# A change to a kernel

A Trainium2 kernel in raw Bass. Each change is traced through the code before it is run; then its result is given, and at the end why.

## The inputs

The reference program's inputs, by name, type and shape:

~~~text
dense_ctx: float32 [512, 16]
ids: int32 [512, 39]
tbl_0: float32 [1000, 16]
tbl_1: float32 [12500, 16]
tbl_2: float32 [1000, 16]
tbl_3: float32 [12500, 16]
tbl_4: float32 [12500, 16]
tbl_5: float32 [12500, 16]
tbl_6: float32 [125000, 16]
tbl_7: float32 [1250, 16]
tbl_8: float32 [125000, 16]
tbl_9: float32 [12500, 16]
tbl_10: float32 [1250, 16]
tbl_11: float32 [12500, 16]
tbl_12: float32 [125000, 16]
tbl_13: float32 [12500, 16]
tbl_14: float32 [1000, 16]
tbl_15: float32 [125000, 16]
tbl_16: float32 [125000, 16]
tbl_17: float32 [1000, 16]
tbl_18: float32 [1250, 16]
tbl_19: float32 [1250, 16]
tbl_20: float32 [125000, 16]
tbl_21: float32 [1000, 16]
tbl_22: float32 [125000, 16]
tbl_23: float32 [12500, 16]
tbl_24: float32 [125000, 16]
tbl_25: float32 [12500, 16]
tbl_26: float32 [1250, 16]
tbl_27: float32 [12500, 16]
tbl_28: float32 [12500, 16]
tbl_29: float32 [1000, 16]
tbl_30: float32 [1000, 16]
tbl_31: float32 [12500, 16]
tbl_32: float32 [125000, 16]
tbl_33: float32 [1000, 16]
tbl_34: float32 [1000, 16]
tbl_35: float32 [12500, 16]
tbl_36: float32 [1250, 16]
tbl_37: float32 [12500, 16]
tbl_38: float32 [125000, 16]
W_top1: float32 [272, 512]
b_top1: float32 [512]
W_top2: float32 [512, 256]
b_top2: float32 [256]
W_top3: float32 [256, 1]
L0_rec_W0: float32 [1521, 128]
L0_rec_W1: float32 [4992, 128]
~~~

## The kernel

This version passes the check below. Parts that the changes do not touch are left out, as marked.

~~~python
from contextlib import ExitStack
import concourse.bass as bass
from concourse import mybir
F32 = mybir.dt.float32
F32R = mybir.dt.float32r
BF16 = mybir.dt.bfloat16
F16 = mybir.dt.float16
I32 = mybir.dt.int32
ALU = mybir.AluOpType
ACT = mybir.ActivationFunctionType
P = 128
B, NF, D, O = 512, 39, 16, 128
CTX, H1, H2 = 16, 512, 256
TILE = 128
TILES = B // TILE
PAIRS = NF * (NF + 1) // 2
KT = -(-PAIRS // P)
REM = PAIRS - (KT - 1) * P
LEAP = 32
R = 3 * NF
COLS = 512
GROUPS = TILE * D // COLS
GB = COLS // D
BB = P // D
SUB = GB // BB
HALVES = 2
HB = BB // HALVES
HP = P // HALVES
MX = NF + 1
SELS = KT + 1
GS = TILES * GROUPS
M1, M2 = H1 // P, H2 // P
STEP = KT
BACK = STEP - 1
ROWS0 = 2 * NF
TURNED = R + BACK
EARLY = 32
CHUNKS = 4
NR = 9
NL = 2
NE = 2
CH = GS * CHUNKS
LOOK_P = 125
LOOK_T = 2
LOOK_S = 8
MID_S = 10
PARTS = 3
UNREAD = 8
def tiles_of(i):
    return (0,) if i == 0 else (2 * i - 1, 2 * i)
def right_index(c):
    return c // CHUNKS * (CHUNKS - 1) + max(c % CHUNKS - 1, 0)
def right_chunk(rc):
    return rc // (CHUNKS - 1) * CHUNKS + 1 + rc % (CHUNKS - 1)
def turns_first(q):
    return q % GROUPS == GROUPS - 1 and q < GS - 1
L2_SHARE = 6
def layer2_part(c):
    t, i = c // (GROUPS * CHUNKS) - 1, c % (GROUPS * CHUNKS) - (CHUNKS + 1)
    if t < 0 or t == TILES - 1 or i < 0:
        return None
    m0 = i * L2_SHARE
    return (t, m0, min(m0 + L2_SHARE, NF)) if m0 < NF else None
def mlp_tile(q):
    return q // GROUPS - 1 if q % GROUPS == GROUPS - 1 and q >= GROUPS else None
def turn_entries():
    tile = [[("tile", t, b) for b in range(4)] for t in range(TILES)]
    e = [[("e", q, 0)] for q in range(GS)]
    z = [[("z", q, j) for j in range(SUB)] for q in range(GS)]
    out = tile[0]
    for q in range(GS):
        out = out + (tile[q // GROUPS + 1] if turns_first(q) else []) + (z[q - 1] if q else []) + e[q]
    return out + z[GS - 1]
def field(m):
    return (m - BACK) % NF
def cin_tower(nc, A, out):
    ctx = ExitStack()
    with ctx:
        def sb(name, shape, dt=F32):
            return ctx.enter_context(nc.sbuf_tensor(name, shape, dt))
        def sem(name):
            return ctx.enter_context(nc.semaphore(name))
        def windows(ap, offset, *dims):
            return bass.AP(ap.tensor, ap.offset + offset, [ap.ap[0]] + [list(d) for d in dims])
# ... lines 85 to 87 left out
        looked = [look + mid, look]
        def in_banks(t):
            ends = [0, NL1, NL1 + NM][:len(looked) - t + 1]
            cuts = sorted(set(range(0, ends[-1], 4)) | set(ends))
            return [(n0 // 4, n0 % 4 * TILE, n0, n1) for n0, n1 in zip(cuts, cuts[1:])]
        def gathered(t, f0, f1):
            return sum(1 for f in range(f0, f1) if t >= LOOK_T or f not in looked[t])
        ident = sb("ident", [P, P])
# ... lines 96 to 105 left out
        wt1_ctx = sb("wt1_ctx", [CTX, H1])
        wt2 = sb("wt2", [P, M1, H2])
        wt3 = sb("wt3", [P, M2])
        b1 = sb("b1", [P, M1])
        b2 = sb("b2", [P, M2])
        ctx_t = sb("ctx_t", [CTX, B])
        ids = sb("ids", [P, TILES, NF], I32)
        emb = sb("emb", [P, NE, NF * D])
        ext = sb("ext", [P, D, TURNED])
        turned_room = [sb(f"turned{p}", [P, GROUPS, COLS]) for p in range(2)]
        turned = [there[0:TURNED, :, :] for there in turned_room]
        left = [sb(f"left{p}", [R, COLS]) for p in range(NL)]
        prod0 = [sb(f"prod0{p}", [ROWS0, COLS]) for p in range(2)]
        right_all = sb("right", [P, NR * 2, COLS])
        right = [right_all[:, 2 * p:2 * p + 2, :] for p in range(NR)]
        x1_sb = [sb(f"x1_sb{p}", [P, SUB, O]) for p in range(2)]
        diag = [sb(f"diag{p}", [P, SUB, HB, MX]) for p in range(2)]
        z_all = sb("z_sb", [P, 2, MX, TILE])
        z_sb = [z_all[:, p] for p in range(2)]
# ... lines 125 to 140 left out
        from_ctx = sb("from_ctx", [P, M1, B])
# ... lines 142 to 159 left out
        w0_parts = sb("w0_parts", [P, KT, 2, O], F32R)
        place_all = sb("place", [P, 3, STEP * R], F32R)
        place = [place_all[:, p, :] for p in range(3)]
        bank = [ctx.enter_context(nc.psum_tensor(f"bank{n}", [P, 512], F32)) for n in range(8)]
        ps_x = bank[0:2]
        ps_turn = bank[2:5]
        ps_mlp = bank[5]
        ps_left = bank[6:8]
        ps_place = [bank[n][0:R, :].rearrange("r (k h o) -> r k h o", k=2, o=O) for n in range(4)]
        ps_look_ids = bank[4:8]
        ps_look = bank[4:6]
        ps_mid = bank[6]
        ps_fields = bank[0]
        ps_ctx = bank[1]
        ps_last1 = [bank[n][:, 0:TILE] for n in (6, 7, 0, 1)]
        ps_last2 = bank[2:2 + M2]
        ps_last_y = bank[4]
        turn_order = turn_entries()
        def turn_bank(*entry):
            return ps_turn[turn_order.index(entry) % 3]
        def x_bank(q):
            return ps_x[q % 2]
        s_ids = sem("s_ids")
        s_look_tbl = sem("s_look_tbl")
# ... lines 184 to 197 left out
        s_look_ids_sb = sem("s_look_ids_sb")
        s_look_hot = sem("s_look_hot")
        s_look = sem("s_look")
        s_look_emb = sem("s_look_emb")
# ... lines 202 to 205 left out
        s_ctx_in = sem("s_ctx_in")
# ... lines 207 to 215 left out
        s_ones = sem("s_ones")
        s_gather_early = [sem(f"s_gather_early{t}") for t in range(TILES)]
        s_gather = [sem(f"s_gather{t}") for t in range(TILES)]
        s_ext = sem("s_ext")
        s_turn = sem("s_turn")
        s_turned_a = sem("s_turned_a")
        s_turned_d = sem("s_turned_d")
        s_left_in = [sem(f"s_left_in{p}") for p in range(NL)]
        s_right_in = [sem(f"s_right_in{p}") for p in range(NR)]
        s_left_ps = sem("s_left_ps")
        s_shift = sem("s_shift")
        s_left_first = sem("s_left_first")
        s_prod = sem("s_prod")
        s_l1 = sem("s_l1")
        s_x1 = sem("s_x1")
        s_m = sem("s_m")
        s_diag = sem("s_diag")
        s_z = sem("s_z")
        s_z_sb = sem("s_z_sb")
        s_r2 = sem("s_r2")
        s_r2_sb = sem("s_r2_sb")
        s_ctx = sem("s_ctx")
        s_from_ctx = sem("s_from_ctx")
# ... lines 239 to 244 left out
        s_y_sb = sem("s_y_sb")
# ... lines 246 to 248 left out
        def _(sp):
            sp.dma_start(ids[:, :, :], A["ids"].rearrange("(t p) f -> p t f", p=P)).then_inc(s_ids, 16)
            sp.dma_start(ident[:, :], A["ident"]).then_inc(s_ident, 16)
            sp.dma_start(sel[:, :, :], A["sel"][0:NF, :, :].bitcast(BF16)).then_inc(s_sel, 16)
            sp.dma_start(w0, A["w0"].rearrange("p k o -> p (k o)")).then_inc(s_w0, 16)
            sp.dma_start(w0_mirror, A["w0_mirror"].rearrange("p k o -> p (k o)")).then_inc(s_w0, 16)
            for n, f in enumerate(look):
                sp.dma_start(look_tbl[:, n, :, :], A[f"tbl_{f}"].rearrange("(p s) d -> p s d", s=LOOK_S)).then_inc(s_look_tbl, 16)
            for n, f in enumerate(mid):
                sp.dma_start(mid_tbl[:, n, :, :], A[f"tbl_{f}"].rearrange("(p s) d -> p s d", s=MID_S)).then_inc(s_mid_tbl, 16)
            sp.dma_start(wt1_ctx[:, :], A["wt1_ctx"]).then_inc(s_ctx_in, 16)
            sp.dma_start(ctx_t[:, :], A["ctx_t"]).then_inc(s_ctx_in, 16)
            sp.dma_start(b1[:, :], A["b1"]).then_inc(s_ctx_in, 16)
            sp.dma_start(w1[:, :, :], A["w1"]).then_inc(s_w1, 16)
            sp.dma_start(wt1[:, :, :], A["wt1"]).then_inc(s_wt, 16)
            sp.dma_start(wt2[:, :, :], A["wt2"]).then_inc(s_wt, 16)
            sp.dma_start(wt3[:, :], A["wt3"]).then_inc(s_wt, 16)
            sp.dma_start(b2[:, :], A["b2"]).then_inc(s_wt, 16)
            def load_left(q):
                t, g = divmod(q, GROUPS)
                if q > NL:
                    sp.wait_ge(s_left_ps, q - NL)
                for i in range(3):
                    sp.dma_start(left[q % NL][i * NF:(i + 1) * NF, :],
                                 turned[t % 2][BACK + STEP * i:BACK + STEP * i + NF, g, :],
                                 ).then_inc(s_left_in[q % NL], 16)
            def load_right(c):
                q, i = divmod(c, CHUNKS)
                t, g = divmod(q, GROUPS)
                rc = right_index(c)
                if rc >= NR:
                    sp.wait_ge(s_l1, right_chunk(rc - NR) + 1)
                for n, k in enumerate(tiles_of(i)):
                    sp.dma_start(right[rc % NR][0:R, n, :], turned[t % 2][k:k + R, g, :]).then_inc(s_right_in[rc % NR], 16)
            for q in range(GS):
                if q % GROUPS == 0:
                    sp.wait_ge(s_turned_a, 2 * (q // GROUPS + 1))
                    sp.wait_ge(s_turned_d, 2 * (q // GROUPS + 1))
                if q > 0:
                    load_left(q)
                for i in range(1, CHUNKS):
                    load_right(q * CHUNKS + i)
            sp.wait_ge(s_y_sb, TILES)
            sp.dma_start(out.rearrange("b o -> o b"), y_sb[:, :]).then_inc(s_out, 16)
            sp.wait_ge(s_out, 16)
        @block.gpsimd
        def _(pool):
            nc.gpsimd.iota(number_i[:, :], pattern=[[0, 1]], base=0, channel_multiplier=1).then_inc(s_look_first, 1)
            nc.gpsimd.iota(look_first[:, 0:1], pattern=[[0, 1]], base=0, channel_multiplier=LOOK_S).then_inc(s_look_first, 1)
            nc.gpsimd.iota(look_first[:, 1:2], pattern=[[0, 1]], base=0, channel_multiplier=MID_S).then_inc(s_look_first, 1)
            nc.gpsimd.iota(places_i, pattern=[[1, STEP * R]], base=0, channel_multiplier=0).then_inc(s_places, 1)
            pool.wait_ge(s_ids, 16)
            for t in range(TILES):
                if t >= NE:
                    pool.wait_ge(s_ext, 3 * (t - NE + 1))
                for f in range(NF):
                    if gathered(t, f, f + 1) == 0:
                        continue
                    nc.gpsimd.indirect_dma_start(
                        out=emb[:, t % NE, f * D:(f + 1) * D], out_offset=None, in_=A[f"tbl_{f}"],
                        in_offset=bass.IndirectOffsetOnAxis(ap=ids[:, t, f:f + 1], axis=0),
                    ).then_inc(s_gather_early[t] if f < EARLY else s_gather[t], 16)
        def take_turned(copy, t, b):
            return copy(turned[t % 2][:, :, :].rearrange("r g (j d b) -> r d (g j) b", d=D, b=HB)[:, b * 4:(b + 1) * 4, :, :],
                        turn_bank("tile", t, b)[0:TURNED, :].rearrange("r (d n b) -> r d n b", d=4, b=HB))
        @block.scalar
        def _(act):
            def extend(t, f0, f1):
                fields = emb[:, t % NE, :].rearrange("p (f d) -> p d f", d=D)
                thrice = ext[:, :, BACK:TURNED].rearrange("p d (i f) -> p i d f", i=3)
                nc.scalar.copy(thrice[:, :, :, f0:f1], fields[:, :, f0:f1].unsqueeze(1).to_broadcast([P, 3, D, f1 - f0]),
                               ).then_inc(s_ext, 1)
            def extend_early(t):
                if t:
                    act.wait_ge(s_turn, 4 * t)
                if t < LOOK_T:
                    act.wait_ge(s_look_emb, sum(len(looked[u]) for u in range(t + 1)))
                act.wait_ge(s_gather_early[t], 16 * gathered(t, 0, EARLY))
                extend(t, 0, EARLY)
            def extend_late(t):
                act.wait_ge(s_gather[t], 16 * gathered(t, EARLY, NF))
                extend(t, EARLY, NF)
                nc.scalar.copy(ext[:, :, 0:BACK], emb[:, t % NE, :].rearrange("p (f d) -> p d f", d=D)[:, :, NF - BACK:NF],
                               ).then_inc(s_ext, 1)
            def take_turned_a(t):
                for b in (0, 2):
                    act.wait_ge(s_turn, 4 * t + b + 1)
                    take_turned(nc.scalar.copy, t, b).then_inc(s_turned_a, 1)
            def take_left(q):
                act.wait_ge(s_left_in[q % NL], 48 * ((q + 1) // NL))
                if q >= 2:
                    act.wait_ge(s_prod, (q - 1) * CHUNKS)
                nc.scalar.copy(ps_left[q % 2][0:R, :], left[q % NL][0:R, :]).then_inc(s_left_ps, 1)
            def take_x1(q):
                act.wait_ge(s_l1, (q + 1) * CHUNKS)
                nc.scalar.copy(x1_sb[q % 2][:, :, :],
                               x_bank(q)[:, :].rearrange("p (j o) -> p j o", j=SUB)).then_inc(s_x1, 1)
            def take_z(q, j):
                act.wait_ge(s_z, q * SUB + j + 1)
                t, g = divmod(q, GROUPS)
                n, h = divmod(j, HALVES)
                b0 = g * GB + n * 2 * BB
                nc.scalar.copy(z_sb[t % 2][:, :, b0:b0 + 2 * BB].rearrange("n m (i h b) -> n h i b m", i=2, h=HALVES)[:, h],
                               turn_bank("z", q, j)[:, 0:BB * MX].rearrange("n (i b m) -> n i b m", i=2, m=MX)).then_inc(s_z_sb, 1)
            def take_r2(t):
                act.wait_ge(s_r2, t + 1)
                nc.scalar.copy(r2_sb[:, :], ps_mlp[:, 0:TILE]).then_inc(s_r2_sb, 1)
            def take_h1(t):
                act.wait_ge(s_h1_sum, t + 1)
                nc.scalar.activation(h1_sb[:, :, :], h1_sum[:, :, :], ACT.Relu).then_inc(s_h1_sb, 1)
            def take_h2(t):
                act.wait_ge(s_h2, t + 1)
                for m in range(M2):
                    last = nc.scalar.activation(h2_sb[:, m, :], ps_mlp[:, m * TILE:(m + 1) * TILE], ACT.Relu,
                                                bias=b2[:, m:m + 1])
                last.then_inc(s_h2_sb, 1)
            def take_y(t):
                act.wait_ge(s_y, t + 1)
                nc.scalar.copy(y_sb[:, t * TILE:(t + 1) * TILE], ps_mlp[0:1, 0:TILE]).then_inc(s_y_sb, 1)
# ... lines 368 to 386 left out
            act.wait_ge(s_mid_tbl, 16 * NM)
            nc.scalar.copy(mid_parts[:, :, :, 0, :], mid_tbl[:, :, :, :]).then_inc(s_mid_part, 1)
            act.wait_ge(s_mid_rest, 1)
            nc.scalar.copy(mid_parts[:, :, :, 1, :], mid_tbl[:, :, :, :]).then_inc(s_mid_part, 1)
            act.wait_ge(s_placed, KT)
            for n, ps in enumerate(ps_place):
                k0, k1 = 2 * n, min(2 * n + 2, KT)
                nc.scalar.copy(wr[:, k0:k1, :], ps[:, 0:k1 - k0, 0, :]).then_inc(s_wr_a, 1)
            extend_early(0)
            extend_late(0)
            take_turned_a(0)
            act.wait_ge(s_ctx_in, 16 * 3)
            act.wait_ge(s_wt, 16 * 4)
            for q in range(GS):
                for i in range(CHUNKS):
                    c = q * CHUNKS + i
                    before = layer2_part(c - 1) if c else None
                    if before and before[2] == NF:
                        take_r2(before[0])
                    if i == 0 and turns_first(q):
                        extend_late(q // GROUPS + 1)
                    if q > 0 and i == 0:
                        take_x1(q - 1)
                    if i == 0 and turns_first(q):
                        take_turned_a(q // GROUPS + 1)
                    if q > 0 and mlp_tile(q - 1) is not None and i == 0:
                        take_h2(mlp_tile(q - 1))
                    if q == 0:
                        act.wait_ge(s_ctx, i + 1)
                        nc.scalar.activation(from_ctx[:, i, :], ps_ctx[:, :], ACT.Identity,
                                             bias=b1[:, i:i + 1]).then_inc(s_from_ctx, 1)
                    if i == 1 and q < GS - 1:
                        take_left(q + 1)
                    if q > 0 and 1 <= i < 3:
                        take_z(q - 1, 2 * i - 2)
                        take_z(q - 1, 2 * i - 1)
                    if q > 0 and mlp_tile(q - 1) is not None and i == 2:
                        take_y(mlp_tile(q - 1))
                    if mlp_tile(q) is not None and i == 2:
                        take_h1(mlp_tile(q))
                    if i == CHUNKS - 1 and turns_first(q + 1):
                        extend_early((q + 1) // GROUPS + 1)
            take_x1(GS - 1)
            take_h2(TILES - 2)
            take_y(TILES - 2)
            for j in range(SUB):
                take_z(GS - 1, j)
            take_r2(TILES - 1)
            for m in range(M1):
                act.wait_ge(s_h1, TILES - 1 + m + 1)
                nc.scalar.activation(h1_sb[:, m, :], ps_last1[m], ACT.Relu, bias=b1[:, m:m + 1]).then_inc(s_h1_sb, 1)
            for m in range(M2):
                act.wait_ge(s_h2, TILES - 1 + m + 1)
                nc.scalar.activation(h2_sb[:, m, :], ps_last2[m][:, 0:TILE], ACT.Relu,
                                     bias=b2[:, m:m + 1]).then_inc(s_h2_sb, 1)
# ... lines 442 to 444 left out
        def _(dve):
            def take_turned_d(t):
                for b in (1, 3):
                    dve.wait_ge(s_turn, 4 * t + b + 1)
                    take_turned(nc.vector.tensor_copy, t, b).then_inc(s_turned_d, 1)
            def multiply(c):
                if c >= CH:
                    return
                q, i = divmod(c, CHUNKS)
                t, g = divmod(q, GROUPS)
                if i == 0:
                    if q:
                        dve.wait_ge(s_left_ps, q)
                    else:
                        dve.wait_ge(s_left_first, 1)
                    if q >= 2:
                        dve.wait_ge(s_l1, (q - 2) * CHUNKS + 1)
                    nc.vector.tensor_tensor(prod0[q % 2][:, :], turned[t % 2][0:ROWS0, g, :], ps_left[q % 2][0:ROWS0, :],
                                            ALU.mult).then_inc(s_prod, 1)
                    return
                rc = right_index(c)
                dve.wait_ge(s_right_in[rc % NR], 32 * (rc // NR + 1))
                nc.vector.tensor_tensor(right[rc % NR][0:R], right[rc % NR][0:R],
                                        ps_left[q % 2][0:R, :].unsqueeze(1).to_broadcast([R, 2, COLS]),
                                        ALU.mult).then_inc(s_prod, 1)
            def spread(q, j):
                if j == 0:
                    dve.wait_ge(s_m, q + 1)
                if q >= 2:
                    dve.wait_ge(s_z, (q - 2) * SUB + j // 2 * 2 + 2)
                e_m = turn_bank("e", q, 0)[:, j * NF:(j + 1) * NF].unsqueeze(1)
                nc.vector.tensor_tensor(diag[q % 2][:, j, :, 0:NF], e_m.to_broadcast([P, HB, NF]),
                                        own[:, :].unsqueeze(2).to_broadcast([P, HB, NF]),
                                        ALU.mult).then_inc(s_diag, 1)
            def add_ctx(t):
                dve.wait_ge(s_h1, t + 1)
                dve.wait_ge(s_from_ctx, M1)
                nc.vector.tensor_tensor(h1_sum[:, :, :], ps_mlp[:, :].rearrange("p (m b) -> p m b", m=M1),
                                        from_ctx[:, :, t * TILE:(t + 1) * TILE], ALU.add).then_inc(s_h1_sum, 1)
# ... lines 484 to 486 left out
                def step(last, n):
                    last.then_inc(s_where, 1)
                    dve.wait_ge(s_where, n)
# ... lines 490 to 510 left out
            def meet(k2):
                r = P if k2 < KT - 1 else REM
                if k2 >= 3:
                    dve.wait_ge(s_placed, k2 - 2)
                nc.vector.tensor_scalar(place[k2 % 3][0:r, :], places[0:r, :], where[11][0:r, k2:k2 + 1], None,
                                        ALU.is_equal).then_inc(s_place, 1)
            def compare(t, n):
                nc.vector.tensor_scalar(look_hot[:, n, :, :], look_ids[t][:, :, :], float(n), look_first_f[:, 0:1],
                                        ALU.subtract, ALU.is_equal).then_inc(s_look_hot, 1)
            def compare_mid(n):
                nc.vector.tensor_scalar(mid_hot[:, n, :, :], mid_ids[:, :, :], float(n), look_first_f[:, 1:2],
                                        ALU.subtract, ALU.is_equal).then_inc(s_mid_hot, 1)
            def add_parts(t, ps, fields):
                for n, f in enumerate(fields):
                    nc.vector.tensor_reduce(emb[:, t, f * D:(f + 1) * D],
                                            ps[:, n * PARTS * D:(n + 1) * PARTS * D].rearrange("b (a d) -> b d a", d=D),
                                            mybir.AxisListType.X, ALU.add).then_inc(s_look_emb, 1)
            def take_look(t):
                dve.wait_ge(s_look, t + 1)
                add_parts(t, ps_look[t], look)
# ... lines 531 to 585 left out
            add_parts(0, ps_mid, mid)
            for k2 in range(4, KT):
                meet(k2)
            dve.wait_ge(s_placed, KT)
            for n, ps in enumerate(ps_place):
                k0, k1 = 2 * n, min(2 * n + 2, KT)
                dve.wait_ge(s_wr_a, n + 1)
                nc.vector.tensor_tensor(wr[:, k0:k1, :], wr[:, k0:k1, :], ps[:, 0:k1 - k0, 1, :], ALU.add).then_inc(s_wr_d, 1)
            dve.wait_ge(s_look_ids_sb, len(in_banks(0)) + len(in_banks(1)))
            for n in range(LOOK_S):
                compare(1, n)
            take_turned_d(0)
            for c in range(3):
                multiply(c)
            for q in range(GS):
                for i in range(CHUNKS):
                    c = q * CHUNKS + i
                    if q > 0 and i == 0:
                        for j in range(SUB):
                            spread(q - 1, j)
                    if i == 0 and turns_first(q):
                        take_turned_d(q // GROUPS + 1)
                    if i == 2 and mlp_tile(q) is not None:
                        add_ctx(mlp_tile(q))
                    multiply(c + 3)
                    if q == 1 and i == 3:
                        take_look(1)
            for j in range(SUB):
                spread(GS - 1, j)
        @block.tensor
        def _(pe):
            def take_turn(*entry):
                e = turn_order.index(entry)
                if e >= 3:
                    kind, n, j = turn_order[e - 3]
                    if kind == "tile":
                        pe.wait_ge(s_turned_d if j % 2 else s_turned_a, 2 * n + j // 2 + 1)
                    elif kind == "e":
                        pe.wait_ge(s_diag, (n + 1) * SUB)
                    else:
                        pe.wait_ge(s_z_sb, n * SUB + j + 1)
                return turn_bank(*entry)
            def turn_tile(t):
                for b in range(4):
                    ps = take_turn("tile", t, b)
                    if b == 0:
                        pe.wait_ge(s_ext, 3 * (t + 1))
                    for d in range(4):
                        last = nc.tensor.transpose(ps[0:TURNED, d * TILE:(d + 1) * TILE], ext[:, b * 4 + d, :], ident[:, :])
                    last.then_inc(s_turn, 1)
            def layer1(c):
                q, i = divmod(c, CHUNKS)
                x = x_bank(q)
                r = R if i else ROWS0
                if i == 0 and q == 1:
                    pe.wait_ge(s_from_ctx, M1)
                if i == 0 and q >= 2:
                    pe.wait_ge(s_x1, q - 1)
                pe.wait_ge(s_prod, c + 1)
                for n, k in enumerate(tiles_of(i)):
                    prod = right[right_index(c) % NR][0:r, n, :] if i else prod0[q % 2][:, :]
                    for j in range(SUB):
                        last = nc.tensor.matmul(x[:, j * O:(j + 1) * O], prod[:, j * P:(j + 1) * P], wr[0:r, k, :],
                                                start=(k == 0 and j == 0), stop=(k == KT - 1 and j == SUB - 1))
                last.then_inc(s_l1, 1)
            def turn_e(q):
                t, g = divmod(q, GROUPS)
                ps = take_turn("e", q, 0)
                for j in range(SUB):
                    last = nc.tensor.transpose(ps[:, j * NF:(j + 1) * NF], turned[t % 2][0:NF, g, j * P:(j + 1) * P],
                                               ident[0:NF, 0:NF])
                last.then_inc(s_m, 1)
            def interact(q, n):
                if n == 0:
                    pe.wait_ge(s_x1, q + 1)
                z = [take_turn("z", q, 2 * n + h) for h in range(HALVES)]
                for i in range(2):
                    j = 2 * n + i
                    pe.wait_ge(s_diag, q * SUB + j + 1)
                    for h in range(HALVES):
                        rows = slice(h * HP, (h + 1) * HP)
                        last = nc.tensor.matmul(z[h][:, i * HB * MX:(i + 1) * HB * MX], x1_sb[q % 2][rows, j, :],
                                                diag[q % 2][rows, j, :, :].rearrange("p b m -> p (b m)"), start=True, stop=True)
                        if i == 1:
                            last.then_inc(s_z, 1)
            def layer2(t, m0, m1):
                if m0 == 0:
                    pe.wait_ge(s_z_sb, (t + 1) * (GROUPS * SUB))
                    if t:
                        pe.wait_ge(s_y_sb, t)
                for m in range(m0, m1):
                    last = nc.tensor.matmul(ps_mlp[:, 0:TILE], w1[:, field(m), :], z_sb[t % 2][:, m, :],
                                            start=(m == 0), stop=(m == NF - 1))
                if m1 == NF:
                    last.then_inc(s_r2, 1)
            def hidden1(t):
                pe.wait_ge(s_r2_sb, t + 1)
                for m in range(M1):
                    o, w = ps_mlp[:, m * TILE:(m + 1) * TILE], slice(m * P, (m + 1) * P)
                    nc.tensor.matmul(o, wt1[:, 0, w], z_sb[t % 2][:, NF, :], start=True, stop=False)
                    last = nc.tensor.matmul(o, wt1[:, 1, w], r2_sb[:, :], start=False, stop=True)
                last.then_inc(s_h1, 1)
            def hidden2(t):
                pe.wait_ge(s_h1_sb, t + 1)
                for m in range(M2):
                    for c in range(M1):
                        last = nc.tensor.matmul(ps_mlp[:, m * TILE:(m + 1) * TILE], wt2[:, c, m * P:(m + 1) * P],
                                                h1_sb[:, c, :], start=(c == 0), stop=(c == M1 - 1))
                last.then_inc(s_h2, 1)
            def output(t):
                pe.wait_ge(s_h2_sb, t + 1)
                for c in range(M2):
                    last = nc.tensor.matmul(ps_mlp[0:1, 0:TILE], wt3[:, c:c + 1], h2_sb[:, c, :],
                                            start=(c == 0), stop=(c == M2 - 1))
                last.then_inc(s_y, 1)
            def broadcast_ids(t):
                for n, f in enumerate(looked[t]):
                    nc.tensor.matmul(ps_look_ids[n // 4][0:LOOK_P, n % 4 * TILE:(n % 4 + 1) * TILE],
                                     ids_f[:, t, f:f + 1].to_broadcast([P, LOOK_P]), ident[:, :],
                                     start=True, stop=True).then_inc(s_look_ids, 1)
            def look_up(t):
                pe.wait_ge(s_look_part, 2)
                pe.wait_ge(s_look_rest, 2)
                for i in range(LOOK_S):
                    pe.wait_ge(s_look_hot, t * LOOK_S + i + 1)
                    for n in range(NL1):
                        last = nc.tensor.matmul(ps_look[t][:, n * PARTS * D:(n + 1) * PARTS * D], look_hot[:, i, n, :],
                                                look_parts[:, n, i, :, :].rearrange("p a d -> p (a d)"),
                                                start=(i == 0 and n == 0), stop=(i == LOOK_S - 1 and n == NL1 - 1))
                last.then_inc(s_look, 1)
            def look_up_mid():
                pe.wait_ge(s_mid_part, 2)
                pe.wait_ge(s_mid_rest, 2)
                pe.wait_ge(s_mid_hot, MID_S)
                for i in range(MID_S):
                    for n in range(NM):
                        last = nc.tensor.matmul(ps_mid[:, n * PARTS * D:(n + 1) * PARTS * D], mid_hot[:, i, n, :],
                                                mid_parts[:, n, i, :, :].rearrange("p a d -> p (a d)"),
                                                start=(i == 0 and n == 0), stop=(i == MID_S - 1 and n == NM - 1))
                last.then_inc(s_mid, 1)
            def place_weights(k2):
                r = P if k2 < KT - 1 else REM
                pe.wait_ge(s_place, k2 + 1)
                for k in range(KT):
                    last = nc.tensor.matmul(ps_place[k // 2][:, k % 2].rearrange("r h o -> r (h o)"),
                                            place[k2 % 3][0:r, k * R:(k + 1) * R],
                                            w0_parts[0:r, k2, :, :].rearrange("p h o -> p (h o)"),
                                            start=(k2 == 0 and k % 2 == 0),
                                            stop=(k2 == KT - 1 and (k % 2 == 1 or k == KT - 1)))
                last.then_inc(s_placed, 1)
# ... lines 736 to 751 left out
            look_up_mid()
            for k2 in range(2, KT):
                place_weights(k2)
            look_up(1)
            pe.wait_ge(s_wr_a, len(ps_place))
            pe.wait_ge(s_wr_d, len(ps_place))
            pe.wait_ge(s_ext, 1)
            for n in range(UNREAD):
                nc.tensor.matmul(ps_ctx[:, :], w0_parts[:, 0, 0, :], w0_parts[:, 0:2, :, :].rearrange("p k h o -> p (k h o)"),
                                 start=True, stop=True)
            pe.wait_ge(s_ident, 16)
            pe.wait_ge(s_ones, 2)
            turn_tile(0)
            pe.wait_ge(s_shift, 3)
            pe.wait_ge(s_turned_a, 2)
            pe.wait_ge(s_turned_d, 2)
            nc.tensor.matmul(ps_left[0][0:R, :], shift[:, :], turned[0][0:NF, 0, :], start=True, stop=True).then_inc(s_left_first, 1)
            pe.wait_ge(s_ctx_in, 16 * 3)
            pe.wait_ge(s_w1, 16)
            pe.wait_ge(s_wt, 16 * 4)
            for q in range(GS):
                for i in range(CHUNKS):
                    c = q * CHUNKS + i
                    layer1(c)
                    if i == 0 and turns_first(q):
                        turn_tile(q // GROUPS + 1)
                    if q == 0:
                        if i:
                            pe.wait_ge(s_from_ctx, i)
                        nc.tensor.matmul(ps_ctx[:, :], wt1_ctx[:, i * P:(i + 1) * P], ctx_t[:, :],
                                         start=True, stop=True).then_inc(s_ctx, 1)
                    if q > 0 and 1 <= i < 3:
                        interact(q - 1, i - 1)
                    if i == 3:
# ... lines 786 to 821 left out
_TABLES = [f"tbl_{f}" for f in range(NF)]
def _places():
    return ([[(row, k)] for k in range(KT - 1) for row in range(P)]
            + [[(row + LEAP * place, KT - 1) for place in range(3)] for row in range(REM)])
def _left(row):
    low = 3 * LEAP
    return row % LEAP if row < low else LEAP + (row - low) % (NF - LEAP)
_PAIRS = [(m, n) for n in range(NF) for m in range(n + 1)]
def _first_order():
    return {place: pair for pair, places in zip(_PAIRS, _places()) for place in places}
# ... lines 832 to 900 left out
def kernel(**inputs):
    import concourse.bacc as _bacc
    from concourse.bass_utils import run_bass_kernel_spmd as _run
    nc = _bacc.Bacc("TRN2", target_bir_lowering=False, num_devices=1)
    arrays, args = {}, {}
    for name, a in _laid_out(inputs).items():
        arrays[f"in_{name}"] = a
        args[name] = nc.dram_tensor(f"in_{name}", a.shape, mybir.dt.from_np(a.dtype), kind="ExternalInput").ap()
    y = nc.dram_tensor("out_y", (B, 1), F32, kind="ExternalOutput").ap()
    cin_tower(nc, args, y)
    return _run(nc, [arrays], core_ids=[0]).results[0]["out_y"]
~~~

## The check

Each version is built for the chip and then run in the instruction-level simulator with its race detector on. The run must end, and the outputs must be finite and agree with the reference within bounds. A version can fail by a data race, a semaphore race, a deadlock, NaN or inf, wrong values, a read of memory that it has not written, or a refusal by the build. The simulator fills memory that was never written with NaN and refuses most reads of bytes that still belong to an earlier tile.

## Change 1, to the kernel above

~~~diff
--- before.py
+++ after.py
@@ -34,7 +34,8 @@
 BACK = STEP - 1
 ROWS0 = 2 * NF
 TURNED = R + BACK
-EARLY = 32
+EARLY = NF - BACK
+EXT = 5
 CHUNKS = 4
 NR = 9
 NL = 2
@@ -45,7 +46,7 @@
 LOOK_S = 8
 MID_S = 10
 PARTS = 3
-UNREAD = 8
+UNREAD = 5
 def tiles_of(i):
     return (0,) if i == 0 else (2 * i - 1, 2 * i)
 def right_index(c):
@@ -54,6 +55,8 @@
     return rc // (CHUNKS - 1) * CHUNKS + 1 + rc % (CHUNKS - 1)
 def turns_first(q):
     return q % GROUPS == GROUPS - 1 and q < GS - 1
+def turn_chunk(q):
+    return 0 if q < GROUPS else 1
 L2_SHARE = 6
 def layer2_part(c):
     t, i = c // (GROUPS * CHUNKS) - 1, c % (GROUPS * CHUNKS) - (CHUNKS + 1)
@@ -170,13 +173,23 @@
         ps_look = bank[4:6]
         ps_mid = bank[6]
         ps_fields = bank[0]
-        ps_ctx = bank[1]
+        ps_ctx = [bank[7], bank[6], bank[1], bank[7]]
+        ps_unread = bank[0]
+        ps_right_first = [bank[4], bank[3]]
         ps_last1 = [bank[n][:, 0:TILE] for n in (6, 7, 0, 1)]
         ps_last2 = bank[2:2 + M2]
         ps_last_y = bank[4]
         turn_order = turn_entries()
         def turn_bank(*entry):
             return ps_turn[turn_order.index(entry) % 3]
+        def z_bank(q, j):
+            return ps_mlp if (q, j) == (GS - 1, SUB - 1) else turn_bank("z", q, j)
+        def z_copy(copy, q, j):
+            t, g = divmod(q, GROUPS)
+            n, h = divmod(j, HALVES)
+            b0 = g * GB + n * 2 * BB
+            return copy(z_sb[t % 2][:, :, b0:b0 + 2 * BB].rearrange("n m (i h b) -> n h i b m", i=2, h=HALVES)[:, h],
+                        z_bank(q, j)[:, 0:BB * MX].rearrange("n (i b m) -> n i b m", i=2, m=MX))
         def x_bank(q):
             return ps_x[q % 2]
         s_ids = sem("s_ids")
@@ -216,6 +229,7 @@
         s_ones = sem("s_ones")
         s_gather_early = [sem(f"s_gather_early{t}") for t in range(TILES)]
         s_gather = [sem(f"s_gather{t}") for t in range(TILES)]
+        s_gather_last = [sem(f"s_gather_last{t}") for t in range(TILES)]
         s_ext = sem("s_ext")
         s_turn = sem("s_turn")
         s_turned_a = sem("s_turned_a")
@@ -225,6 +239,8 @@
         s_left_ps = sem("s_left_ps")
         s_shift = sem("s_shift")
         s_left_first = sem("s_left_first")
+        s_right_first = sem("s_right_first")
+        s_left_first_sb = sem("s_left_first_sb")
         s_prod = sem("s_prod")
         s_l1 = sem("s_l1")
         s_x1 = sem("s_x1")
@@ -232,6 +248,7 @@
         s_diag = sem("s_diag")
         s_z = sem("s_z")
         s_z_sb = sem("s_z_sb")
+        s_z_last = sem("s_z_last")
         s_r2 = sem("s_r2")
         s_r2_sb = sem("s_r2_sb")
         s_ctx = sem("s_ctx")
@@ -266,6 +283,8 @@
             sp.dma_start(b2[:, :], A["b2"]).then_inc(s_wt, 16)
             def load_left(q):
                 t, g = divmod(q, GROUPS)
+                if q == NL:
+                    sp.wait_ge(s_prod, 2)
                 if q > NL:
                     sp.wait_ge(s_left_ps, q - NL)
                 for i in range(3):
@@ -287,7 +306,8 @@
                 if q > 0:
                     load_left(q)
                 for i in range(1, CHUNKS):
-                    load_right(q * CHUNKS + i)
+                    if (q, i) != (0, 1):
+                        load_right(q * CHUNKS + i)
             sp.wait_ge(s_y_sb, TILES)
             sp.dma_start(out.rearrange("b o -> o b"), y_sb[:, :]).then_inc(s_out, 16)
             sp.wait_ge(s_out, 16)
@@ -300,42 +320,45 @@
             pool.wait_ge(s_ids, 16)
             for t in range(TILES):
                 if t >= NE:
-                    pool.wait_ge(s_ext, 3 * (t - NE + 1))
+                    pool.wait_ge(s_ext, EXT * (t - NE + 1))
                 for f in range(NF):
                     if gathered(t, f, f + 1) == 0:
                         continue
                     nc.gpsimd.indirect_dma_start(
                         out=emb[:, t % NE, f * D:(f + 1) * D], out_offset=None, in_=A[f"tbl_{f}"],
                         in_offset=bass.IndirectOffsetOnAxis(ap=ids[:, t, f:f + 1], axis=0),
-                    ).then_inc(s_gather_early[t] if f < EARLY else s_gather[t], 16)
+                    ).then_inc(s_gather_early[t] if f < EARLY else s_gather[t] if f < NF - 1 else s_gather_last[t], 16)
         def take_turned(copy, t, b):
             return copy(turned[t % 2][:, :, :].rearrange("r g (j d b) -> r d (g j) b", d=D, b=HB)[:, b * 4:(b + 1) * 4, :, :],
                         turn_bank("tile", t, b)[0:TURNED, :].rearrange("r (d n b) -> r d n b", d=4, b=HB))
         @block.scalar
         def _(act):
-            def extend(t, f0, f1):
+            def extend_early(t, i):
+                if i == 0:
+                    if t:
+                        act.wait_ge(s_turn, 4 * t)
+                    if t < LOOK_T:
+                        act.wait_ge(s_look_emb, sum(len(looked[u]) for u in range(t + 1)))
+                    act.wait_ge(s_gather_early[t], 16 * gathered(t, 0, EARLY))
                 fields = emb[:, t % NE, :].rearrange("p (f d) -> p d f", d=D)
-                thrice = ext[:, :, BACK:TURNED].rearrange("p d (i f) -> p i d f", i=3)
-                nc.scalar.copy(thrice[:, :, :, f0:f1], fields[:, :, f0:f1].unsqueeze(1).to_broadcast([P, 3, D, f1 - f0]),
-                               ).then_inc(s_ext, 1)
-            def extend_early(t):
-                if t:
-                    act.wait_ge(s_turn, 4 * t)
-                if t < LOOK_T:
-                    act.wait_ge(s_look_emb, sum(len(looked[u]) for u in range(t + 1)))
-                act.wait_ge(s_gather_early[t], 16 * gathered(t, 0, EARLY))
-                extend(t, 0, EARLY)
-            def extend_late(t):
-                act.wait_ge(s_gather[t], 16 * gathered(t, EARLY, NF))
-                extend(t, EARLY, NF)
-                nc.scalar.copy(ext[:, :, 0:BACK], emb[:, t % NE, :].rearrange("p (f d) -> p d f", d=D)[:, :, NF - BACK:NF],
-                               ).then_inc(s_ext, 1)
+                nc.scalar.copy(ext[:, :, BACK + i * NF:BACK + i * NF + EARLY], fields[:, :, 0:EARLY]).then_inc(s_ext, 1)
+            def extend_late(t, f0, f1):
+                fields = emb[:, t % NE, :].rearrange("p (f d) -> p d f", d=D)
+                nc.scalar.copy(windows(ext[:, :, :], f0 - EARLY, (NF, 4), (TURNED, D), (1, f1 - f0)),
+                               fields[:, :, f0:f1].unsqueeze(1).to_broadcast([P, 4, D, f1 - f0])).then_inc(s_ext, 1)
+            def extend_rest(t):
+                act.wait_ge(s_gather[t], 16 * gathered(t, EARLY, NF - 1))
+                extend_late(t, EARLY, NF - 1)
+                act.wait_ge(s_gather_last[t], 16)
+                extend_late(t, NF - 1, NF)
             def take_turned_a(t):
                 for b in (0, 2):
                     act.wait_ge(s_turn, 4 * t + b + 1)
                     take_turned(nc.scalar.copy, t, b).then_inc(s_turned_a, 1)
             def take_left(q):
                 act.wait_ge(s_left_in[q % NL], 48 * ((q + 1) // NL))
+                if q == 1:
+                    act.wait_ge(s_from_ctx, M1)
                 if q >= 2:
                     act.wait_ge(s_prod, (q - 1) * CHUNKS)
                 nc.scalar.copy(ps_left[q % 2][0:R, :], left[q % NL][0:R, :]).then_inc(s_left_ps, 1)
@@ -345,11 +368,11 @@
                                x_bank(q)[:, :].rearrange("p (j o) -> p j o", j=SUB)).then_inc(s_x1, 1)
             def take_z(q, j):
                 act.wait_ge(s_z, q * SUB + j + 1)
-                t, g = divmod(q, GROUPS)
-                n, h = divmod(j, HALVES)
-                b0 = g * GB + n * 2 * BB
-                nc.scalar.copy(z_sb[t % 2][:, :, b0:b0 + 2 * BB].rearrange("n m (i h b) -> n h i b m", i=2, h=HALVES)[:, h],
-                               turn_bank("z", q, j)[:, 0:BB * MX].rearrange("n (i b m) -> n i b m", i=2, m=MX)).then_inc(s_z_sb, 1)
+                z_copy(nc.scalar.copy, q, j).then_inc(s_z_sb, 1)
+            def take_ctx(m):
+                act.wait_ge(s_ctx, m + 1)
+                nc.scalar.activation(from_ctx[:, m, :], ps_ctx[m][:, :], ACT.Identity,
+                                     bias=b1[:, m:m + 1]).then_inc(s_from_ctx, 1)
             def take_r2(t):
                 act.wait_ge(s_r2, t + 1)
                 nc.scalar.copy(r2_sb[:, :], ps_mlp[:, 0:TILE]).then_inc(s_r2_sb, 1)
@@ -392,10 +415,17 @@
             for n, ps in enumerate(ps_place):
                 k0, k1 = 2 * n, min(2 * n + 2, KT)
                 nc.scalar.copy(wr[:, k0:k1, :], ps[:, 0:k1 - k0, 0, :]).then_inc(s_wr_a, 1)
-            extend_early(0)
-            extend_late(0)
+            act.wait_ge(s_ctx_in, 16 * 3)
+            take_ctx(0)
+            take_ctx(1)
+            for i in range(3):
+                extend_early(0, i)
+            extend_rest(0)
             take_turned_a(0)
-            act.wait_ge(s_ctx_in, 16 * 3)
+            act.wait_ge(s_left_first, 1)
+            nc.scalar.copy(left[0][0:R, :], ps_left[0][0:R, :]).then_inc(s_left_first_sb, 1)
+            take_ctx(2)
+            take_ctx(3)
             act.wait_ge(s_wt, 16 * 4)
             for q in range(GS):
                 for i in range(CHUNKS):
@@ -403,33 +433,35 @@
                     before = layer2_part(c - 1) if c else None
                     if before and before[2] == NF:
                         take_r2(before[0])
-                    if i == 0 and turns_first(q):
-                        extend_late(q // GROUPS + 1)
                     if q > 0 and i == 0:
                         take_x1(q - 1)
-                    if i == 0 and turns_first(q):
+                    if turns_first(q) and i == turn_chunk(q):
                         take_turned_a(q // GROUPS + 1)
                     if q > 0 and mlp_tile(q - 1) is not None and i == 0:
                         take_h2(mlp_tile(q - 1))
-                    if q == 0:
-                        act.wait_ge(s_ctx, i + 1)
-                        nc.scalar.activation(from_ctx[:, i, :], ps_ctx[:, :], ACT.Identity,
-                                             bias=b1[:, i:i + 1]).then_inc(s_from_ctx, 1)
-                    if i == 1 and q < GS - 1:
+                    if i == 1 and q < GS - 1 and not turns_first(q):
                         take_left(q + 1)
+                    if turns_first(q + 1) and q >= GROUPS and 1 <= i < 3:
+                        extend_early((q + 1) // GROUPS + 1, i - 1)
                     if q > 0 and 1 <= i < 3:
                         take_z(q - 1, 2 * i - 2)
                         take_z(q - 1, 2 * i - 1)
+                    if turns_first(q + 1) and q < GROUPS and i == 2:
+                        extend_early(1, 0)
+                        extend_early(1, 1)
+                    if i == turn_chunk(q) + 1 and turns_first(q):
+                        take_left(q + 1)
                     if q > 0 and mlp_tile(q - 1) is not None and i == 2:
                         take_y(mlp_tile(q - 1))
                     if mlp_tile(q) is not None and i == 2:
                         take_h1(mlp_tile(q))
                     if i == CHUNKS - 1 and turns_first(q + 1):
-                        extend_early((q + 1) // GROUPS + 1)
+                        extend_early((q + 1) // GROUPS + 1, 2)
+                        extend_rest((q + 1) // GROUPS + 1)
             take_x1(GS - 1)
             take_h2(TILES - 2)
             take_y(TILES - 2)
-            for j in range(SUB):
+            for j in (0, 2):
                 take_z(GS - 1, j)
             take_r2(TILES - 1)
             for m in range(M1):
@@ -456,14 +488,22 @@
                     if q:
                         dve.wait_ge(s_left_ps, q)
                     else:
-                        dve.wait_ge(s_left_first, 1)
+                        dve.wait_ge(s_left_first_sb, 1)
                     if q >= 2:
                         dve.wait_ge(s_l1, (q - 2) * CHUNKS + 1)
-                    nc.vector.tensor_tensor(prod0[q % 2][:, :], turned[t % 2][0:ROWS0, g, :], ps_left[q % 2][0:ROWS0, :],
+                    nc.vector.tensor_tensor(prod0[q % 2][:, :], turned[t % 2][0:ROWS0, g, :],
+                                            (ps_left[q % 2] if q else left[0])[0:ROWS0, :],
                                             ALU.mult).then_inc(s_prod, 1)
                     return
                 rc = right_index(c)
-                dve.wait_ge(s_right_in[rc % NR], 32 * (rc // NR + 1))
+                if rc == 0:
+                    for n in range(2):
+                        dve.wait_ge(s_right_first, n + 1)
+                        last = nc.vector.tensor_tensor(right[0][0:R, n, :], ps_right_first[n][0:R, :], left[0][0:R, :],
+                                                       ALU.mult)
+                    last.then_inc(s_prod, 1)
+                    return
+                dve.wait_ge(s_right_in[rc % NR], 32 * (rc // NR + (1 if rc % NR else 0)))
                 nc.vector.tensor_tensor(right[rc % NR][0:R], right[rc % NR][0:R],
                                         ps_left[q % 2][0:R, :].unsqueeze(1).to_broadcast([R, 2, COLS]),
                                         ALU.mult).then_inc(s_prod, 1)
@@ -586,13 +626,15 @@
             add_parts(0, ps_mid, mid)
             for k2 in range(4, KT):
                 meet(k2)
+            dve.wait_ge(s_look_ids_sb, len(in_banks(0)) + len(in_banks(1)))
+            for n in range(LOOK_S // 2):
+                compare(1, n)
             dve.wait_ge(s_placed, KT)
             for n, ps in enumerate(ps_place):
                 k0, k1 = 2 * n, min(2 * n + 2, KT)
                 dve.wait_ge(s_wr_a, n + 1)
                 nc.vector.tensor_tensor(wr[:, k0:k1, :], wr[:, k0:k1, :], ps[:, 0:k1 - k0, 1, :], ALU.add).then_inc(s_wr_d, 1)
-            dve.wait_ge(s_look_ids_sb, len(in_banks(0)) + len(in_banks(1)))
-            for n in range(LOOK_S):
+            for n in range(LOOK_S // 2, LOOK_S):
                 compare(1, n)
             take_turned_d(0)
             for c in range(3):
@@ -603,20 +645,28 @@
                     if q > 0 and i == 0:
                         for j in range(SUB):
                             spread(q - 1, j)
-                    if i == 0 and turns_first(q):
+                    if turns_first(q) and i == turn_chunk(q):
                         take_turned_d(q // GROUPS + 1)
                     if i == 2 and mlp_tile(q) is not None:
                         add_ctx(mlp_tile(q))
-                    multiply(c + 3)
+                    if turns_first(q) and turn_chunk(q) == 1 and i in (1, 2):
+                        if i == 2:
+                            multiply(c + 2)
+                            multiply(c + 3)
+                    else:
+                        multiply(c + 3)
                     if q == 1 and i == 3:
                         take_look(1)
             for j in range(SUB):
                 spread(GS - 1, j)
+            for j in (1, 3):
+                dve.wait_ge(s_z, (GS - 1) * SUB + j + 1)
+                z_copy(nc.vector.tensor_copy, GS - 1, j).then_inc(s_z_last, 1)
         @block.tensor
         def _(pe):
             def take_turn(*entry):
                 e = turn_order.index(entry)
-                if e >= 3:
+                if e >= 3 and entry != ("z", GS - 1, SUB - 1):
                     kind, n, j = turn_order[e - 3]
                     if kind == "tile":
                         pe.wait_ge(s_turned_d if j % 2 else s_turned_a, 2 * n + j // 2 + 1)
@@ -624,12 +674,12 @@
                         pe.wait_ge(s_diag, (n + 1) * SUB)
                     else:
                         pe.wait_ge(s_z_sb, n * SUB + j + 1)
-                return turn_bank(*entry)
+                return z_bank(*entry[1:]) if entry[0] == "z" else turn_bank(*entry)
             def turn_tile(t):
                 for b in range(4):
                     ps = take_turn("tile", t, b)
                     if b == 0:
-                        pe.wait_ge(s_ext, 3 * (t + 1))
+                        pe.wait_ge(s_ext, EXT * (t + 1))
                     for d in range(4):
                         last = nc.tensor.transpose(ps[0:TURNED, d * TILE:(d + 1) * TILE], ext[:, b * 4 + d, :], ident[:, :])
                     last.then_inc(s_turn, 1)
@@ -659,6 +709,8 @@
                 if n == 0:
                     pe.wait_ge(s_x1, q + 1)
                 z = [take_turn("z", q, 2 * n + h) for h in range(HALVES)]
+                if (q, n) == (GS - 1, 1):
+                    pe.wait_ge(s_y_sb, TILES - 1)
                 for i in range(2):
                     j = 2 * n + i
                     pe.wait_ge(s_diag, q * SUB + j + 1)
@@ -670,7 +722,11 @@
                             last.then_inc(s_z, 1)
             def layer2(t, m0, m1):
                 if m0 == 0:
-                    pe.wait_ge(s_z_sb, (t + 1) * (GROUPS * SUB))
+                    if t < TILES - 1:
+                        pe.wait_ge(s_z_sb, (t + 1) * (GROUPS * SUB))
+                    else:
+                        pe.wait_ge(s_z_sb, TILES * GROUPS * SUB - 2)
+                        pe.wait_ge(s_z_last, 2)
                     if t:
                         pe.wait_ge(s_y_sb, t)
                 for m in range(m0, m1):
@@ -723,6 +779,9 @@
                                                 mid_parts[:, n, i, :, :].rearrange("p a d -> p (a d)"),
                                                 start=(i == 0 and n == 0), stop=(i == MID_S - 1 and n == NM - 1))
                 last.then_inc(s_mid, 1)
+            def part_of_ctx(m):
+                nc.tensor.matmul(ps_ctx[m][:, :], wt1_ctx[:, m * P:(m + 1) * P], ctx_t[:, :],
+                                 start=True, stop=True).then_inc(s_ctx, 1)
             def place_weights(k2):
                 r = P if k2 < KT - 1 else REM
                 pe.wait_ge(s_place, k2 + 1)
@@ -752,12 +811,19 @@
             look_up_mid()
             for k2 in range(2, KT):
                 place_weights(k2)
-            look_up(1)
+            pe.wait_ge(s_ctx_in, 16 * 3)
+            part_of_ctx(0)
+            pe.wait_ge(s_look_emb, len(looked[0]))
+            part_of_ctx(1)
             pe.wait_ge(s_wr_a, len(ps_place))
             pe.wait_ge(s_wr_d, len(ps_place))
+            part_of_ctx(2)
+            look_up(1)
+            pe.wait_ge(s_from_ctx, 2)
+            part_of_ctx(3)
             pe.wait_ge(s_ext, 1)
             for n in range(UNREAD):
-                nc.tensor.matmul(ps_ctx[:, :], w0_parts[:, 0, 0, :], w0_parts[:, 0:2, :, :].rearrange("p k h o -> p (k h o)"),
+                nc.tensor.matmul(ps_unread[:, :], w0_parts[:, 0, 0, :], w0_parts[:, 0:2, :, :].rearrange("p k h o -> p (k h o)"),
                                  start=True, stop=True)
             pe.wait_ge(s_ident, 16)
             pe.wait_ge(s_ones, 2)
@@ -766,20 +832,17 @@
             pe.wait_ge(s_turned_a, 2)
             pe.wait_ge(s_turned_d, 2)
             nc.tensor.matmul(ps_left[0][0:R, :], shift[:, :], turned[0][0:NF, 0, :], start=True, stop=True).then_inc(s_left_first, 1)
-            pe.wait_ge(s_ctx_in, 16 * 3)
+            for n, k in enumerate(tiles_of(1)):
+                nc.tensor.matmul(ps_right_first[n][0:R, :], ident[0:TURNED, k:k + R], turned[0][0:TURNED, 0, :],
+                                 start=True, stop=True).then_inc(s_right_first, 1)
             pe.wait_ge(s_w1, 16)
             pe.wait_ge(s_wt, 16 * 4)
             for q in range(GS):
                 for i in range(CHUNKS):
                     c = q * CHUNKS + i
                     layer1(c)
-                    if i == 0 and turns_first(q):
+                    if turns_first(q) and i == turn_chunk(q):
                         turn_tile(q // GROUPS + 1)
-                    if q == 0:
-                        if i:
-                            pe.wait_ge(s_from_ctx, i)
-                        nc.tensor.matmul(ps_ctx[:, :], wt1_ctx[:, i * P:(i + 1) * P], ctx_t[:, :],
-                                         start=True, stop=True).then_inc(s_ctx, 1)
                     if q > 0 and 1 <= i < 3:
                         interact(q - 1, i - 1)
                     if i == 3:
~~~

### Trace

1. Hunks in order.
- Constants: EARLY 32→33, EXT=5, UNREAD 8→5; `turn_chunk` is 0 for q<4, else 1.
- Banks: `ps_ctx` = 7,6,1,7; `ps_unread` = 0; `ps_right_first` = 4,3; `z_bank` sends (15,3) to bank 5; `z_copy` is shared.
- Semaphores: `s_gather_last`, `s_right_first`, `s_left_first_sb`, `s_z_last`.
- SP: `load_left(2)` waits `s_prod` 2; load_right(1) is dropped.
- Pool: waits EXT multiples; field 38 has its own semaphore.
- ACT: ext is built in five copies; context parts are taken early; left[0] is copied from PSUM; turns and `take_left` move; the tail takes z 0 and 2.
- DVE: chunks 0 and 1 read left[0], chunk 1 also reads PSUM; compares split; multiplies shift at q=7 and 11; tail copies z 1 and 3.
- PE: waits follow; context matmuls move forward; two identity matmuls build chunk 1.

2. Does the new ext layout equal the old one? NF=39, BACK=6, TURNED=123. Early copies put fields 0..32 at 6+39i. `windows(ext, f0 - EARLY, (NF, 4), (TURNED, D), ...)` puts fields 33..38 at 0..5, 39..44, 78..83 and 117..122. All 123 columns are covered once; the largest index is 5+117+15·123=1967, inside 1968. Input and output are both [P,4,D,n].

3. `s_ext` counts: three early plus two late is 5 per tile, matching `EXT * (t + 1)`. For t=1, q=2 runs parts 0 and 1 at i=2, then part 2 and the rest at i=3. For t=2, q=6 runs part 0 at i=1, part 1 at i=2, and part 2 and the rest at i=3. `s_turn` 4t before part 0 guards the overwrite. Pool at t=2 waits 5, at t=3 waits 10; all readers of that emb slot are counted.

4. Can `act.wait_ge(s_gather_last[t], 16)` hang? It does if field 38 is in looked[0] or looked[1], as then no gather increments it. The lists `look` and `mid` are defined in lines left out, so this stays open and no fault can be rested on it.

5. Context bank 7. `part_of_ctx(0)` follows look_up_mid and place_weights(6). Bank 7 holds broadcast ids 12 to 14. NL1·48 must fit 512 columns, so NL1≤10 and these ids can only be mid fields of t=0. `pe.wait_ge(s_mid_hot, MID_S)` shows the mid compares finished, hence their ids had left the bank. Bank 6 is `ps_mid`: `s_look_emb ≥ len(looked[0])` covers the reduction reading it. Bank 1 comes after all four `s_wr_a` and `s_wr_d`. The second bank 7 use waits `s_from_ctx` 2.

6. Next users of those banks: ps_left[0] (bank 6) is written by PE after that `s_from_ctx` 2. ps_left[1] (bank 7) is written by take_left(1), which waits `s_from_ctx` M1=4. x_bank(1) waits 4 in layer1. Bank 0 for UNREAD follows the same wr waits, and layer1(0) starts it over with start=True; the PSUM page of the Trainium skill says this clears the whole bank's bits in the written quadrants, so the discarded values cannot enter.

7. Startup cycle? PE issues ctx 0 and 1 and waits for wr. ACT's wr copies need only `s_placed`; ACT then takes ctx 0 and 1. DVE's wr additions need `s_wr_a`, then the last compares release look_up(1). PE gets `s_from_ctx` 2 and issues ctx 3. ACT extends, PE turns tile 0, issues left and right, ACT copies left and takes ctx 2 and 3. Every wait points backwards.

8. Compares 0..3 of t=1 now overwrite `look_hot` earlier. Has look_up(0) finished reading? meet(6) waits `s_placed` 4, and those place_weights stand after look_up_mid; look_up(0) itself is in the omitted PE lines ahead, as the printed tail has only look_up(1). Matmuls complete in program order by the TensorE page, so the reads are over.

9. Chunk 1. With `ident[0:TURNED, k:k+R]` the product is row k+m of turned: k=1 uses rows 1..117, k=2 rows 2..118, the rows the DMA brought. K=123, M=117, N=512 fit one bank. PE has waited `s_turned_a` and `s_turned_d` 2, so banks 3 and 4 are free. DVE waits each `s_right_first`, and each multiply has one PSUM and one SBUF input. Bank 3 next goes to turn_e(0), bank 4 to z(0,0); the latter follows layer1(1) with `s_prod` 2, and the former's call is unprinted, though `if i == 3:` opens there.

10. Does the skipped load upset slot 0? rc=9 (c=13) waits `s_l1` 2, so PE has read DVE's product. Its first two DMAs make 32, and `32 * (9 // 9 + 0)` asks 32. rc=18 asks 64. Other slots keep the old count.

11. left[0]: ACT writes, `s_left_first_sb` admits DVE, multiply(0) and (1) read it, and load_left(2) waits `s_prod` 2. take_left(2) expects 48, exactly that load. multiply(2) and (3) still read ps_left[0], and take_left(2) waits `s_prod` 4. The unmarked first half of multiply(1) precedes its marked second half; the PSUM page states the VectorE queue is strict FIFO.

12. Turn moves, q=7. DVE: multiply(31) at i=0, take_turned_d(2) at i=1, add_ctx then multiply(32),(33) at i=2, (34) at i=3: each once, in order. PE's layer1(28..31) need `s_prod` 32, already issued. ACT takes the turn at i=1, then z(6,0..1); at i=2 z(6,2..3), then take_left(8). That wants 48·4: loads 2, 4, 6 and 8, the last released by `s_turned` 6. add_ctx(0) ahead of multiply(32) needs hidden1 before layer1(32); that call is left out, but take_h1 at q=7, i=2 places it in that group. At q=3, take_left(4) follows z(2,1), and PE's interact(2,0) needs nothing from it.

13. Tail. ACT's z increments end at 62, DVE adds 2 to `s_z_last`; layer2(3) waits both. z(15,3) goes to bank 5 after `s_y_sb` 3. Could that wait hang? The old z(15,3) waited for z(15,0)'s copy, which ACT issued after take_y(2); the unedited PE order therefore already places output(2) earlier. DVE waits `s_z` 62 and 64, ACT 61 and 63. The copies write disjoint h columns of z_sb[1], and its tile 1 readers precede on PE.

14. No contradiction was found in the printed lines. The riskiest new access is DVE's read of banks 4 and 3 with a PE-built right operand, closed by `dve.wait_ge(s_right_first, n + 1)` and, for reuse, `s_prod`. The remaining doubts are field 38 and the unseen hidden1 place, both of which would be hangs. The forecast is a pass.

Verdict before the run: it passes the check (chance of passing: 84 in 100).

### Result

The version passed the check. It also gave the right result on a Trainium2 chip.

## Why change 1 passed

A near version failed with a data race:

~~~text
RaceCondition: Single-core race (core 0)
WRITE(bank7) without proper synchronization with prior op READ(bank7) which is Activation instruction #36, but this WRITE is only synchronized with Activation instructions through #33.
Prior Instruction I-753 : ACT Activation wait:S[s_ctx]>=4 out=[dt.float32@from_ctx_set+1536:[[2048, 128], [1, 512]]] in=[dt.float32@bank7_set:[[512, 128], [1, 512]], dt.float32@b1_set+3:[[4, 128], [1, 1]], 1, 0] func=ActivationFunctionType.Identity  update:S[s_from_ctx]++1
Current Instruction I-756 : ACT TensorCopy wait:S[s_left_in1]>=48 out=[dt.float32@bank7_set:[[512, 117], [1, 512]]] in=[dt.float32@left1_set:[[512, 117], [1, 512]]]  update:S[s_left_ps]++1
~~~

From that version to this one:

~~~diff
--- before.py
+++ after.py
@@ -358,4 +358,6 @@
             def take_left(q):
                 act.wait_ge(s_left_in[q % NL], 48 * ((q + 1) // NL))
+                if q == 1:
+                    act.wait_ge(s_from_ctx, M1)
                 if q >= 2:
                     act.wait_ge(s_prod, (q - 1) * CHUNKS)
~~~

The new `ps_ctx = [bank[7], bank[6], bank[1], bank[7]]` makes the last context part share bank 7 with `ps_left[1]`. `take_ctx(3)` reads bank 7 through an `nc.scalar.activation`; then `take_left(1)` writes it with `nc.scalar.copy`. Both run on ACT.

In `take_left`, `if q == 1: act.wait_ge(s_from_ctx, M1)` keeps them apart. M1 is 512 / 128 = 4, and the fourth `s_from_ctx` increment is attached to `take_ctx(3)` itself, so the write starts after that read has completed. Only `take_ctx` raises that semaphore, and all four calls precede the wait on ACT, so it cannot hang.

The near version lacks only this wait. Its message names the pair: I-753, which waits `s_ctx` 4 and reads bank 7, and I-756, which waits `s_left_in1` 48 and writes bank 7. That DMA wait says nothing about I-753; the write was synchronized with ACT instructions only through #33, and the read is #36.

The rule, from the message, is that issue order on ACT does not order a later compute write after an earlier compute read in the checker. Before the change `ps_ctx` was `bank[1]`, so `take_left(1)` had no such partner. The near version on a chip: not run.

The trace in hindsight. The forecast was right. Step 6 decided it: it pairs bank 7's last context read with `take_left(1)` and quotes the `s_from_ctx` wait of M1=4. Step 8 is loose: `s_placed` 4 counts `place_weights` 0 to 3, and only 2 and 3 of these are printed after `look_up_mid()`; the fourth increment still comes after it, so its ordering holds.

Step 4's open doubt is settled: the run ended, so field 38 was gathered for tiles 0 and 1 too. The unseen place of `hidden1` in step 12 is settled as well, since nothing hung. Steps 5, 8 and 9 leaned partly on left-out lines: the copy of the mid ids, the call of `look_up(0)` and the call of `turn_e(0)`. Step 11 took VectorE FIFO order to cover the unmarked half of `multiply(1)`; the run raised no race there.

To carry over. When a change moves a PSUM result to a bank that the same engine later writes, check that a wait or an explicit drain orders the write after the last read of that bank, since the checker did not accept ACT's issue order as that ordering.
